# Batched hybrid block: attention, feed-forward layers and a selective state-space scan

A Trainium2 kernel in raw Bass, and a series of changes to it. Each change is traced through the code, then its result is given.

The kernel runs as a software pipeline over eight batches: iteration b carries the attention part of batch b together with the scan part of batch b - 1, and prepares the query, key and value tiles of batch b + 1. Each engine has its own instruction stream in one block, with first and last iterations unrolled and the middle ones in a `Fori` loop. TensorE fills the eight PSUM banks with scores, value products, state transposes and split half-precision products. ScalarE does exponentials, activations and evacuations, VectorE the recurrences, normalisations and accumulations, GPSIMD elementwise work, and the sync queue the loads and stores. Buffers and banks are reused by hand, and counted semaphore waits order every hand-over.

## The inputs

The reference program's inputs, by name, type and shape:

~~~text
L0_attn_a_x: float32 [8, 512, 256]
L0_attn_a_w_qkv: float32 [256, 768]
L0_attn_a_q_scale: float32 [16]
L0_attn_a_k_scale: float32 [16]
L0_attn_a_w_proj: float32 [256, 256]
L0_attn_a_b_proj: float32 [256]
L0_attn_b_W_in: float32 [256, 1024]
L0_attn_b_K_conv: float32 [4, 1, 512]
L0_attn_b_b_conv: float32 [512]
L0_attn_b_W_x: float32 [256, 96]
L0_attn_b_W_dt: float32 [64, 512]
L0_attn_b_b_dt: float32 [512]
L0_attn_b_A_log: float32 [512, 16]
L0_attn_b_D: float32 [512]
L0_attn_b_W_out: float32 [512, 256]
L0_attn_b_b_out: float32 [256]
L0_ffn_W1: float32 [1024, 256]
L0_ffn_b1: float32 [1024]
L0_ffn_W2: float32 [256, 1024]
L0_ffn_b2: float32 [256]
~~~

## The kernel

This version passes the check below. Parts that the changes do not touch are left out, as marked.

~~~python
import numpy as np
import concourse.bass as bass
from concourse import mybir
from contextlib import ExitStack
FP32 = mybir.dt.float32
FP16 = mybir.dt.float16
ALU = mybir.AluOpType
ACT = mybir.ActivationFunctionType
AX = mybir.AxisListType
BATCH, SEQ, DIM = 8, 512, 256
P = 128
TT = SEQ // P
KC = DIM // P
HEADS = 16
HD = DIM // HEADS
HALF = HD // 2
ROWS = 64
D_INNER = 512
DT = D_INNER // P
NS = 16
RANK = 64
XD = RANK + 2 * NS
FF = 1024
FC = FF // P
CONV = 4
PAD = (CONV - 1) // 2
LN_EPS = 1e-5
RMS_EPS = 1e-6
EXP_LN = "natural_log_exp_and_others"
Q_EPS = 1e-5
SHIFT = 3 * HD
GROUP = 4
PSLOTS = 8
ROPE_AT, QK_HIGH_AT = 4, 6
LAG = 2
HSLOTS = 3
LN_BOUND = 256.0
MAX_LOGIT_UNSHIFTED = 60.0
def hybrid_block(nc, t, out, cos_t, sin_t, bt_scratch):
    x_d, y_d = t["L0_attn_a_x"], out
    with ExitStack() as ctx:
        def sb(name, shape, dt=FP32):
            return ctx.enter_context(nc.sbuf_tensor(name, shape, dt))
        def sem(name):
            return ctx.enter_context(nc.semaphore(name))
# ... lines 46 to 55 left out
        w2t = sb("w2t", [P, FC, DIM], FP16)
        bproj = sb("bproj", [P, DIM])
        bout = sb("bout", [P, DIM])
        b2 = sb("b2", [P, DIM])
        b1 = sb("b1", [P, FC])
        bdt = sb("bdt", [P, DT])
        bconv = sb("bconv", [P, DT])
        dskip = sb("dskip", [P, DT])
        kconv = sb("kconv", [P, DT, CONV])
        kmid = sb("kmid", [P, DT])
        aneg = sb("aneg", [P, DT, NS])
        ropec = sb("ropec", [P, 2, TT, HD])
        ropes = sb("ropes", [P, 2, TT, HD])
        identf = sb("identf", [P, P])
        identh = sb("identh", [P, P], FP16)
        sc = sb("sc", [P, 32])
        big_logits = sb("big_logits", [P, 1], mybir.dt.uint32)
        rowmax = sb("rowmax", [P, TT * HEADS])
        ones8 = sb("ones8", [8, P])
# ... lines 75 to 108 left out
        W = TT * SEQ
# ... lines 110 to 120 left out
        LN = {"a": (0, xn, xt_a, (0, 1)), "b": (1, on, xt_b, (4, 5))}
# ... lines 122 to 125 left out
        ldw2 = u[:, :, :].rearrange("p a n -> p (a n)").rearrange("p (c n) -> p c n", c=KC)
        accf = acc[:, :, :].rearrange("p a n -> p (a n)")
        tern1 = accf[:, 0:1024].bitcast(FP16).rearrange("p (f n) -> p f n", f=FC)
        tern2 = accf[:, 1024:2048].bitcast(FP16).rearrange("p (c n) -> p c n", c=KC)
        stmp = du[:, :, :].rearrange("p a n -> p (a n)")
        qsc = sb("qsc", [P, 2, 2, HD])
        ps = ctx.enter_context(nc.psum_tensor("ps", [P, 8, SEQ], FP32))
        psh = [ps[:, i, :].bitcast(FP16) for i in range(8)]
        (A_QKV, A_IN, A_X, G1, G2, MQ, MK, MB, I_QKV, I_IN, I_X, TH1, TH2, NTH1, NTH2, LOGIT, S_H,
         INV_S, EPS_LN, EPS_RMS, IQ, IK, TMP) = range(23)
        def col(i, n=1):
            return sc[:, i:i + n]
        UNITS = 2 * HEADS
        NG = HEADS // GROUP
        PVS = UNITS // GROUP
        def unit(i):
            g, pair, j = i // (2 * GROUP), i // GROUP % 2, i % GROUP
            return g * GROUP + j, 2 * pair
        STATE_BANK = [4, 5, 7]
        Y_BANK = [4, 5, 7, 4]
        QK_BANK = [0, 1, 2, 3, 0, 1, 2, 3]
        V_BANK, QKV_BANK = [2, 2, 3, 3], [0, 1, 2, 3]
        WX_BANK, X_BANK, C_BANK, DT_BANK, RES_BANK = 4, [5, 6, 7, 4], 5, [6, 7, 4, 5], [6, 7, 6, 7]
        n_loads = [0]
        def stand_alone(eng):
            eng.sem_inc(s["waited"], 1)
        def qk_evac(j):
            dst = (qt, kt)[j // 4]
            return dst[:, (j % 4) * 2:(j % 4) * 2 + 2, :], psh[QK_BANK[j]].rearrange("p (a n) -> p a n", a=2)
        def tile_bank(bank, tt):
            return ps[:, bank + tt // 2, (tt % 2) * DIM:(tt % 2 + 1) * DIM]
        def heads_view(flat):
            return flat.rearrange("p (a h d) -> p a h d", a=2 * TT, d=HD)
        names = """ld_w ld_x setup_v setup_p setup_a setup_r setup_t setup_tev setup_ev
                   stats_a mv_a lnv_a rstd_a xn_a xt_a hi_a lo_a stats_b mv_b lnv_b rstd_b xn_b xt_b hi_b lo_b
                   bias_proj bias_f1 bias_f2 bias_out
                   qkv qkv_v qkev vev msq_sq msq_red msq_ln msq_rs qn rot_s ropea roped shifts qhi qlo qktp qkta qktv
                   guard_s guard_m guard_h guard_w guard_t guard_c
                   score prob pv oev otp rden on
                   decay dbu scan htp accd bload0 bload1 bstore
                   ytp yskip y wo woev ontp ocev proj pjev
                   up1 hid1 hhi1 hlo1 down1 fout1 up2 hid2 hhi2 hlo2 down2 fout2
                   xdp xdev ctp cev dtp zc ez lz delta xin mid xcp conv1 conv uu res rescp sres_ du store waited
                   """.split()
        s = {n: sem("s_" + n) for n in names}
        block = ctx.enter_context(nc.Block())
        def iterations(eng, pre, body):
            pre(0)
            body(0, True, False, True)
            with eng.Fori(1, BATCH - 1) as b:
                body(b, True, True, True)
            body(BATCH - 1, True, True, False)
            body(BATCH, False, True, False)
        def ln_set(kind, b):
            if kind == "attn":
                return "a", b if isinstance(b, int) and b < 2 else b * 2 - 2
            if kind == "ffn2":
                return "a", BATCH + b - 1 if isinstance(b, int) and b >= BATCH - 1 else b * 2 + 1
            return "b", b * 2 if kind == "ffn1" else b * 2 + 1
        @block.sync
        def _(sp):
# ... lines 187 to 211 left out
            with nc.allow_non_contiguous_dma(reason="small vectors laid over partitions, once"):
# ... lines 213 to 219 left out
                for dst, src in first + slow:
                    sp.dma_start(dst, src).then_inc(s["ld_w"], 16)
            n_loads[0] = len(first + slow)
            def load_b_row(m, n):
                if n >= 2:
                    sp.wait_ge(s["dbu"], m * NS + n - 1)
                    stand_alone(sp)
                sp.dma_start(bbc[:, n % 2, :], bt_scratch[n, :].partition_broadcast(P)).then_inc(s[("bload0", "bload1")[n % 2]], 16)
            def load_x(b):
                sp.dma_start(xa[:, :, :], x_d[b].rearrange("(a p) n -> p a n", p=P)).then_inc(s["ld_x"], 16)
            def body(b, has_a, has_m, has_next):
                if has_m:
                    for n in range(2, NS):
# ... lines 233 to 237 left out
                if has_a:
                    sp.wait_ge(s["xdev"], b + 1)
                    stand_alone(sp)
                    if has_m:
# ... lines 242 to 265 left out
            def add_bias(dst, bias, kind, b, done):
                st, i = ln_set(kind, b)
                pool.wait_ge(s["xn_" + st], i + 1)
                nc.gpsimd.tensor_tensor(dst[:, :, :], dst[:, :, :],
                                        bias[:, :].unsqueeze(1).to_broadcast([P, TT, DIM]),
                                        ALU.add).then_inc(s[done], 1)
# ... lines 272 to 292 left out
            def pre(b):
                add_bias(xa, bproj, "attn", b, "bias_proj")
                q_k_rotated(b)
# ... lines 296 to 326 left out
        def _(act):
# ... lines 328 to 331 left out
            def ln_scale(kind, b):
                st, i = ln_set(kind, b)
                w = LN[st][0]
                act.wait_ge(s["mv_" + st], i + 1)
                nc.scalar.activation(lnv[:, w, :], mv[:, w, :, 1], ACT.Ln, bias=col(EPS_LN)).then_inc(s["lnv_" + st], 1)
                act.wait_ge(s["lnv_" + st], i + 1)
                nc.scalar.activation(rstd[:, w, :], lnv[:, w, :], ACT.Exp, scale=-0.5).then_inc(s["rstd_" + st], 1)
            def ln_high(kind, b):
                st, i = ln_set(kind, b)
                _, _, xt, (bank, _) = LN[st]
                act.wait_ge(s["xt_" + st], i + 1)
                nc.scalar.activation(xt[:, 0, :, :], ps[:, bank:bank + 2, :], ACT.Copy).then_inc(s["hi_" + st], 1)
            def hidden_chunk(which, i, f):
                bank = (None, 6, 2)[which] + f % 2
                act.wait_ge(s[f"up{which}"], i * FC + f + 1)
                if f >= 4:
                    act.wait_ge(s[f"hlo{which}"], i * FC + f - 3)
                nc.scalar.activation(hid[:, f % 4, :], ps[:, bank, :], ACT.Relu,
                                     bias=b1[:, f:f + 1], scale=col(S_H)).then_inc(s[f"hid{which}"], 1)
                nc.scalar.activation(h_hi[:, f, :], ps[:, bank, :], ACT.Relu,
                                     bias=b1[:, f:f + 1], scale=col(S_H)).then_inc(s[f"hhi{which}"], 1)
            def qkv_out(b, tt):
                q4 = qk.rearrange("p (a b) n -> p a b n", a=2)
                s4 = sq.rearrange("p (a b n) -> p a b n", a=2, b=TT)
                act.wait_ge(s["qkv"], b * TT + tt + 1)
                pq = ps[:, QKV_BANK[tt], :].rearrange("p (a n) -> p a n", a=2)
                nc.scalar.activation(q4[:, :, tt, :], pq, ACT.Copy, scale=col(A_QKV)).then_inc(s["qkev"], 1)
                nc.scalar.activation(s4[:, :, tt, :], pq, ACT.Square, scale=col(A_QKV)).then_inc(s["msq_sq"], 1)
            def rms_scale(b):
                act.wait_ge(s["msq_red"], b + 1)
                nc.scalar.activation(msq[:, :], msq[:, :], ACT.Ln, bias=col(EPS_RMS), scale=1.0 / HD).then_inc(s["msq_ln"], 1)
                act.wait_ge(s["msq_ln"], b + 1)
                nc.scalar.activation(rms[:, :], msq[:, :], ACT.Exp, scale=-0.5).then_inc(s["msq_rs"], 1)
            def qk_high(b):
                act.wait_ge(s["roped"], b + 1)
                for a in range(2):
                    step = 2 - a
                    src = rot[:, a * TT * DIM:(a + 1) * TT * DIM].rearrange("p (h d) -> p h d", d=HD)
                    for c in range(2):
                        o = c * step * HD
                        nc.scalar.activation(qka[:, a, :, o:o + HD], src, ACT.Copy).then_inc(s["qhi"], 1)
            def qk_even(b):
                for j in range(0, 8, 2):
                    act.wait_ge(s["qktp"], b * 8 + j + 1)
                    nc.scalar.activation(*qk_evac(j), ACT.Copy).then_inc(s["qkta"], 1)
            def pre(b):
                ln_scale("attn", b)
                ln_high("attn", b)
                for tt in range(TT):
                    qkv_out(b, tt)
                rms_scale(b)
                qk_high(b)
                qk_even(b)
            def x_out(b, d):
                act.wait_ge(s["xin"], b * DT + d + 1)
                nc.scalar.activation(u[:, d, :], ps[:, X_BANK[d], :], ACT.Copy, scale=kmid[:, d:d + 1]).then_inc(s["mid"], 1)
                nc.scalar.activation(xs[:, d, :], ps[:, X_BANK[d], :], ACT.Copy, scale=col(A_IN)).then_inc(s["xcp"], 1)
            def softplus_exp(b, d):
                act.wait_ge(s["zc"], b * DT + d + 1)
                nc.scalar.activation(zs[:, d, :], zs[:, d, :], ACT.Exp).then_inc(s["ez"], 1)
            def softplus_ln(b):
                for d in range(DT):
                    act.wait_ge(s["ez"], b * DT + d + 1)
                    nc.scalar.activation(zs[:, d, :], zs[:, d, :], ACT.Ln, bias=1.0).then_inc(s["lz"], 1)
            def res_out(b, d):
                act.wait_ge(s["res"], b * DT + d + 1)
                nc.scalar.activation(sres[:, d, :], ps[:, RES_BANK[d], :], ACT.Copy, scale=col(A_IN)).then_inc(s["rescp"], 1)
            def body(b, has_a, has_m, has_next):
                def decays(m, n):
                    if n == 0:
                        act.wait_ge(s["delta"], (m + 1) * DT)
                    if n >= 2:
                        act.wait_ge(s["scan"], m * NS + n - 1)
# ... lines 405 to 408 left out
                def numerators(i):
                    act.wait_ge(s["score"], b * UNITS + i + 1)
                    if i >= PSLOTS:
                        act.wait_ge(s["pv"], b * PVS + (i - PSLOTS) // GROUP + 1)
                    bank = 2 * (i % 2)
                    nc.scalar.activation(prob[:, i % PSLOTS, :, :], ps[:, bank:bank + 2, :], ACT.Exp,
                                         scale=col(LOGIT)).then_inc(s["prob"], 1)
                for n in range(1, NS + LAG):
                    if has_m and n + 1 < NS:
                        decays(b - 1, n + 1)
                    if has_m and n == 1:
                        act.wait_ge(s["rescp"], b * DT)
                        nc.scalar.activation(sres[:, :, :], sres[:, :, :], ACT.Silu).then_inc(s["sres_"], 1)
                        nc.scalar.preload_act_table_set(EXP_LN)
                    if has_a and n >= LAG:
                        numerators(2 * (n - LAG))
                        numerators(2 * (n - LAG) + 1)
                if has_a:
                    act.wait_ge(s["ontp"], b + 1)
                    nc.scalar.activation(oc, ps[:, 4:6, :], ACT.Copy).then_inc(s["ocev"], 1)
                    ln_scale("ffn1", b)
                    ln_high("ffn1", b)
# ... lines 431 to 449 left out
                for f in range(FC):
# ... lines 451 to 453 left out
                        rms_scale(b + 1)
                    if has_a and f == 3:
                        act.wait_ge(s["xdp"], b + 1)
                        if has_m:
                            act.wait_ge(s["bstore"], 16 * b)
                        nc.scalar.activation(xdbl[:, :], ps[0:XD, WX_BANK, :], ACT.Copy, scale=sc[0:XD, A_X:A_X + 1]).then_inc(s["xdev"], 1)
                    if has_a and f in (3, 4):
                        x_out(b, 2 * (f - 3))
                        x_out(b, 2 * (f - 3) + 1)
                    if has_a and f in (6, 7):
                        softplus_exp(b, 2 * (f - 6))
                        softplus_exp(b, 2 * (f - 6) + 1)
                    if has_a and f == 7:
                        softplus_ln(b)
                    if has_next and f == QK_HIGH_AT:
                        qk_high(b + 1)
                    if has_m:
                        hidden_chunk(2, b - 1, f)
                if has_a:
                    for d in range(DT):
                        act.wait_ge(s["conv"], b * DT + d + 1)
                        nc.scalar.activation(u[:, d, :], u[:, d, :], ACT.Silu, bias=bconv[:, d:d + 1]).then_inc(s["uu"], 1)
                    res_out(b, 0)
                    res_out(b, 1)
                    nc.scalar.preload_act_table_set(EXP_LN)
# ... lines 479 to 486 left out
        def _(dve):
# ... lines 488 to 490 left out
            k = [0]
            def link(ins):
                k[0] += 1
                ins.then_inc(s["setup_ev"], 1)
                dve.wait_ge(s["setup_ev"], k[0])
# ... lines 496 to 507 left out
            link(v.tensor_scalar(reddiag[:, 0:8], identf[0:8, 0:8], red[:, 0:1], None, ALU.mult))
            v.tensor_scalar(reddiag[:, 8:16], identf[0:8, 0:8], red[:, 1:2], None, ALU.mult).then_inc(s["setup_v"], 1)
            dve.wait_ge(s["setup_r"], 2)
            link(v.tensor_copy(col(0, 3), ps[:, 1, 0:3]))
# ... lines 512 to 518 left out
            link(v.tensor_scalar(col(LOGIT), col(TMP), float(HD) ** -0.5, None, ALU.mult))
            link(v.tensor_scalar(big_logits[:, :], col(LOGIT), MAX_LOGIT_UNSHIFTED / HD, None, ALU.is_gt))
            link(v.tensor_scalar(col(TH1, 2), col(G1, 2), 1.0 / (FF * DIM), Q_EPS, ALU.mult, ALU.add))
            link(v.tensor_scalar(col(NTH1, 2), col(TH1, 2), -0.5, None, ALU.mult))
            link(v.tensor_scalar(col(TH1, 2), col(TH1, 2), 0.5, None, ALU.mult))
            link(v.tensor_scalar(col(INV_S), col(MB), 1.0 / LN_BOUND, 1.0, ALU.mult, ALU.add))
            link(v.reciprocal(col(S_H), col(INV_S)))
            link(v.tensor_scalar(b1[:, :], b1[:, :], col(S_H), None, ALU.mult))
            for i, src, hi_, lo_ in ((I_QKV, ldq, wqkv_hi, wqkv_lo), (I_IN, ldi, win_hi, win_lo), (I_X, ldx, wx_hi, wx_lo)):
                link(v.tensor_scalar(src, src, col(i), None, ALU.mult))
                link(v.tensor_copy(hi_[:, :, :], src))
                link(v.tensor_tensor(lo_[:, :, :], src, hi_[:, :, :], ALU.subtract))
            for thr, nthr, src, dst in ((TH1, NTH1, ldw1, tern1), (TH2, NTH2, ldw2, tern2)):
                tmp = stmp.rearrange("p (f n) -> p f n", f=src.shape[1])
                link(v.tensor_scalar(tmp, src, col(nthr), None, ALU.is_lt))
                link(v.scalar_tensor_tensor(dst, src, col(thr), tmp, ALU.is_gt, ALU.subtract))
            for a in range(2):
                for tab, w in ((ropec, 0), (ropes, 1)):
                    link(v.tensor_scalar(qsc[:, a, w, :], qsc[:, a, w, :], col(IQ + a), None, ALU.mult))
                    link(v.tensor_tensor(tab[:, a, :, :], tab[:, a, :, :],
                                         qsc[:, a, w, :].unsqueeze(1).to_broadcast([P, TT, HD]), ALU.mult))
            link(v.tensor_scalar(kmid[:, :], kconv[:, :, PAD], col(A_IN), None, ALU.mult))
            dve.wait_ge(s["setup_a"], 1)
            v.tensor_scalar(aneg[:, :, :], aneg[:, :, :], -1.0, None, ALU.mult).then_inc(s["setup_v"], 1)
            for f in range(8):
                dve.wait_ge(s["setup_t"], f + 1)
                if f < 4:
                    dst = w1t[:, f // 2, (f % 2) * 512:(f % 2) * 512 + 512]
                    v.tensor_copy(dst, psh[f][:, 0:512]).then_inc(s["setup_tev"], 1)
                else:
                    g = f - 4
# ... lines 550 to 552 left out
            def guard(b):
# ... lines 554 to 558 left out
                dve.wait_ge(s["guard_m"], (b + 1) * n)
                v.tensor_scalar(qka[:, 0, :, SHIFT], rowmax[:, :], -1.0, None, ALU.mult).then_inc(s["guard_h"], 1)
                dve.wait_ge(s["guard_h"], b + 1)
                v.scalar_tensor_tensor(qka[:, 0, :, SHIFT + 1], rowmax[:, :], -1.0, qka[:, 0, :, SHIFT],
                                       ALU.mult, ALU.subtract).then_inc(s["guard_w"], 1)
                for j in range(4):
                    dve.wait_ge(s["guard_t"], b * 4 + j + 1)
                    v.tensor_copy(*qk_evac(j)).then_inc(s["guard_c"], 1)
            def ln_stats(kind, b, src):
                st, i = ln_set(kind, b)
                w = LN[st][0]
# ... lines 570 to 576 left out
                ins.then_inc(s["mv_" + st], 1)
            def ln_norm(kind, b, src):
                st, i = ln_set(kind, b)
                w, rows, _, _ = LN[st]
                dve.wait_ge(s["rstd_" + st], i + 1)
                for tt in range(TT):
                    ins = v.tensor_scalar(rows[:, tt, :], src[:, tt, :], mv[:, w, tt, 0:1], rstd[:, w, tt:tt + 1],
                                          ALU.subtract, ALU.mult)
                ins.then_inc(s["xn_" + st], 1)
            def ln_low(kind, b):
                st, i = ln_set(kind, b)
                _, _, xt, (bank, _) = LN[st]
                dve.wait_ge(s["hi_" + st], i + 1)
                v.tensor_tensor(xt[:, 1, :, :], ps[:, bank:bank + 2, :], xt[:, 0, :, :], ALU.subtract).then_inc(s["lo_" + st], 1)
            def hidden_low(which, i, f):
                dve.wait_ge(s[f"hhi{which}"], i * FC + f + 1)
                v.tensor_tensor(h_lo[:, f, :], hid[:, f % 4, :], h_hi[:, f, :], ALU.subtract).then_inc(s[f"hlo{which}"], 1)
            def ffn_out(which, i, rows, bias):
                dve.wait_ge(s[f"down{which}"], i + which)
                dve.wait_ge(s[bias], i + 1)
                for tt in range(TT):
                    v.scalar_tensor_tensor(rows[:, tt, :], tile_bank((None, 4, 0)[which], tt), col(INV_S), rows[:, tt, :],
                                           ALU.mult, ALU.add).then_inc(s[f"fout{which}"], 1)
            def scan_step(m, n):
                dve.wait_ge(s["decay"], m * NS + n + 1)
                dve.wait_ge(s["dbu"], m * NS + n + 1)
                flat = hst[:, n % HSLOTS, :, :].rearrange("p d t -> p (d t)")
                v.tensor_tensor_scan(flat, decay[:, n % 2, :, :].rearrange("p d t -> p (d t)"), flat, 0.0,
                                     ALU.mult, ALU.add).then_inc(s["scan"], 1)
            def acc_step(m, n):
                for tt in range(TT):
                    dve.wait_ge(s["htp"], (m * NS + n) * TT + tt + 1)
                    src = ps[:, STATE_BANK[(n * TT + tt) % 3], :]
                    if n == 0:
                        ins = v.tensor_scalar(acc[:, tt, :], src, ctok[:, tt, n:n + 1], None, ALU.mult)
                    else:
                        ins = v.scalar_tensor_tensor(acc[:, tt, :], src, ctok[:, tt, n:n + 1], acc[:, tt, :],
                                                     ALU.mult, ALU.add)
                    ins.then_inc(s["accd"], 1)
            def group_out(b, g):
                dve.wait_ge(s["pv"], b * PVS + 2 * g + 2)
                if g >= 1:
                    dve.wait_ge(s["otp"], b * NG + g)
                v.tensor_copy(ot, ps[:, 6, :]).then_inc(s["oev"], 1)
            def group_norm(b, g):
                dve.wait_ge(s["otp"], b * NG + g + 1)
                o4 = ps[:, 6, :].rearrange("p (t j r) -> p t j r", t=TT, j=GROUP)
                v.reciprocal(rden[:, :, :], o4[:, :, :, HD]).then_inc(s["rden"], 1)
                dve.wait_ge(s["rden"], b * NG + g + 1)
                v.tensor_tensor(on[:, :, g * GROUP * HD:(g + 1) * GROUP * HD].rearrange("p t (j d) -> p t j d", j=GROUP),
                                o4[:, :, :, 0:HD], rden[:, :, :].unsqueeze(3).to_broadcast([P, TT, GROUP, HD]),
                                ALU.mult).then_inc(s["on"], 1)
            def values_out(b):
                for tt in range(TT):
                    dve.wait_ge(s["qkv_v"], b * TT + tt // 2 * 2 + 2)
                    v.tensor_scalar(vaug[:, tt, :, 0:HD], tile_bank(V_BANK[0], tt).rearrange("p (h d) -> p h d", d=HD),
                                    col(A_QKV), None, ALU.mult).then_inc(s["vev"], 1)
            def mean_squares(b):
                dve.wait_ge(s["msq_sq"], (b + 1) * TT)
                v.tensor_reduce(msq[:, :], sq.rearrange("p (a d) -> p a d", d=HD), AX.X, ALU.add).then_inc(s["msq_red"], 1)
            def rope_cos(b):
                dve.wait_ge(s["qn"], b + 1)
                v.tensor_tensor(heads_view(sq), heads_view(qn),
                                ropec[:, :, :, :].rearrange("p a b d -> p (a b) d").unsqueeze(2)
                                .to_broadcast([P, 2 * TT, HEADS, HD]), ALU.mult).then_inc(s["ropea"], 1)
            def qk_low(b):
                dve.wait_ge(s["qhi"], 4 * (b + 1))
                for a in range(2):
                    o = (1 + a) * HD
                    src = rot[:, a * TT * DIM:(a + 1) * TT * DIM].rearrange("p (h d) -> p h d", d=HD)
                    v.tensor_tensor(qka[:, a, :, o:o + HD], src, qka[:, a, :, 0:HD], ALU.subtract).then_inc(s["qlo"], 1)
            def qk_odd(b):
                for j in range(1, 8, 2):
                    dve.wait_ge(s["qktp"], b * 8 + j + 1)
                    v.tensor_copy(*qk_evac(j)).then_inc(s["qktv"], 1)
            def qk_guard(b):
                with dve.If(need_max == 1):
                    guard(b)
                with dve.Else():
                    dve.sem_inc(s["waited"], 1)
            def pre(b):
                dve.wait_ge(s["ld_x"], 16 * (b + 1))
                ln_stats("attn", b, xa)
                ln_norm("attn", b, xa)
                ln_low("attn", b)
                values_out(b)
                mean_squares(b)
                rope_cos(b)
                qk_low(b)
                qk_odd(b)
                qk_guard(b)
            def conv_tile(b, d):
                dve.wait_ge(s["mid"], b * DT + d + 1)
                dve.wait_ge(s["xcp"], b * DT + d + 1)
                others = [j for j in range(CONV) if j != PAD]
                for i, j in enumerate(others):
                    if i > 0:
                        dve.wait_ge(s["conv1"], (b * DT + d) * (len(others) - 1) + i)
                    o = j - PAD
                    to, frm = slice(max(0, -o), SEQ - max(0, o)), slice(max(0, o), SEQ + min(0, o))
                    v.scalar_tensor_tensor(u[:, d, to], xs[:, d, frm], kconv[:, d, j:j + 1], u[:, d, to], ALU.mult,
                                           ALU.add).then_inc(s["conv1"] if i + 1 < len(others) else s["conv"], 1)
            def body(b, has_a, has_m, has_next):
                m = b - 1
                for n in range(NS + 1 + LAG):
                    k = n - LAG
                    if has_m and 0 < n < NS:
                        scan_step(m, n)
                    if has_a and k > GROUP and k % GROUP == 1:
                        group_out(b, k // GROUP - 1)
                    if has_m and 0 < n <= NS:
                        acc_step(m, n - 1)
                    if has_a and k > GROUP and k % GROUP == 2:
                        group_norm(b, k // GROUP - 1)
                    if has_m and n == NS + 1:
                        for d in range(DT):
                            dve.wait_ge(s["ytp"], m * DT + d + 1)
                            v.scalar_tensor_tensor(ybuf[:, d, :], u[:, d, :], dskip[:, d:d + 1], ps[:, Y_BANK[d], :],
                                                   ALU.mult, ALU.add).then_inc(s["yskip"], 1)
                if has_a:
                    group_out(b, NG - 1)
# ... lines 698 to 737 left out
                if has_m:
                    ln_low("ffn2", b)
                if has_a:
                    ln_norm("scan", b, xb)
                for f in range(FC):
                    if has_a and f == 2:
                        ln_low("scan", b)
                    if has_next and f == 2:
                        mean_squares(b + 1)
                    if has_next and f == ROPE_AT:
                        rope_cos(b + 1)
                    if has_a and f in (3, 4):
                        conv_tile(b, f - 3)
                    if has_a and f == 5:
                        dve.wait_ge(s["ctp"], b + 1)
                        v.tensor_copy(ctok[:, :, :], ps[:, C_BANK, :].rearrange("p (t r) -> p t r", t=TT)[:, :, RANK + NS:XD]).then_inc(s["cev"], 1)
                    if has_a and f in (5, 6):
                        for d in range(2 * (f - 5), 2 * (f - 5) + 2):
                            dve.wait_ge(s["dtp"], b * DT + d + 1)
                            v.tensor_scalar(zs[:, d, :], ps[:, DT_BANK[d], :], bdt[:, d:d + 1], 30.0, ALU.add, ALU.min).then_inc(s["zc"], 1)
                    if has_a and f in (5, 6):
                        conv_tile(b, f - 3)
                    if has_a and f == 7:
                        for d in range(DT):
                            dve.wait_ge(s["lz"], b * DT + d + 1)
                            v.scalar_tensor_tensor(delta[:, d, :], ps[:, DT_BANK[d], :], bdt[:, d:d + 1], zs[:, d, :],
                                                   ALU.add, ALU.max).then_inc(s["delta"], 1)
                    if has_m:
                        hidden_low(2, m, f)
                if has_a:
                    for d in range(DT):
                        dve.wait_ge(s["delta"], b * DT + d + 1)
                        dve.wait_ge(s["uu"], b * DT + d + 1)
                        v.tensor_tensor(du[:, d, :], delta[:, d, :], u[:, d, :], ALU.mult).then_inc(s["du"], 1)
                if has_next:
                    qk_low(b + 1)
# ... lines 774 to 782 left out
        def _(pe):
# ... lines 784 to 824 left out
            def ln_transposes(kind, b):
                st, i = ln_set(kind, b)
                _, rows, _, banks = LN[st]
                pe.wait_ge(s["xn_" + st], i + 1)
                for c in range(KC):
                    for tt in range(TT):
                        ins = tp(ps[:, banks[c], tt * P:(tt + 1) * P], rows[:, tt, c * P:(c + 1) * P], identf[:, :])
                ins.then_inc(s["xt_" + st], 1)
            def ln_done(kind, b):
                st, i = ln_set(kind, b)
                pe.wait_ge(s["lo_" + st], i + 1)
# ... lines 836 to 875 left out
            def v_tiles(b):
                ln_done("attn", b)
                for tt in range(TT):
                    split_mm(tile_bank(V_BANK[0], tt), xt_a, wqkv_hi, wqkv_lo, False, slice(tt * P, (tt + 1) * P),
                             slice(2 * DIM, 3 * DIM)).then_inc(s["qkv_v"], 1)
            def qk_tile(b, tt):
                if tt >= 2:
                    pe.wait_ge(s["vev"], b * TT + 2 * (tt - 1))
                split_mm(ps[:, QKV_BANK[tt], :], xt_a, wqkv_hi, wqkv_lo, False, slice(tt * P, (tt + 1) * P),
                         slice(0, 2 * DIM)).then_inc(s["qkv"], 1)
# ... lines 886 to 898 left out
            def pre(b):
                ln_transposes("attn", b)
                v_tiles(b)
                for tt in range(TT):
                    qk_tile(b, tt)
                qk_transposes(b)
            def body(b, has_a, has_m, has_next):
                m = b - 1
                def scores(i):
                    h, k0 = unit(i)
                    r, hp = (h % 2) * ROWS, h // 2
                    if i >= 2:
                        pe.wait_ge(s["prob"], b * UNITS + i - 1)
                    for kk in range(2):
                        ins = mm(ps[:, 2 * (i % 2) + kk, :], kt[r:r + ROWS, hp, (k0 + kk) * P:(k0 + kk + 1) * P],
                                 qt[r:r + ROWS, hp, :], start=True, stop=True)
                    ins.then_inc(s["score"], 1)
                def values(k, kk):
                    g, pair = k // 2, k % 2
                    kc = 2 * pair + kk
                    if has_m and kc == 0 and g == 0:
                        pe.wait_ge(s["rescp"], b * DT)
                    if kc == 0 and g >= 1:
                        pe.wait_ge(s["on"], b * NG + g)
                    if kk == 0:
                        pe.wait_ge(s["prob"], b * UNITS + GROUP * (k + 1))
                    for j in range(GROUP):
                        ins = mm(ps[32 * j:32 * j + 32, 6, :], vaug[:, kc, g * GROUP + j, :],
                                 prob[:, (k * GROUP + j) % PSLOTS, kk, :], start=(kc == 0), stop=(kc == TT - 1))
                    if kk == 1:
                        ins.then_inc(s["pv"], 1)
                def out_rows(g):
                    pe.wait_ge(s["oev"], b * NG + g + 1)
                    for tt in range(TT):
                        ins = tp(ps[:, 6, tt * P:(tt + 1) * P], ot[:, tt * P:(tt + 1) * P], identf[:, :])
                    ins.then_inc(s["otp"], 1)
                def states(n, tiles):
                    if n == 0:
                        pe.wait_ge(s["delta"], b * DT)
                        pe.wait_ge(s["cev"], b)
                    pe.wait_ge(s["scan"], m * NS + n + 1)
                    for tt in tiles:
                        j = n * TT + tt
                        if j == 2:
                            pe.wait_ge(s["rescp"], b * DT)
                        if j >= 3:
                            pe.wait_ge(s["accd"], m * NS * TT + j - 2)
                        for d in range(DT):
                            ins = tp(ps[:, STATE_BANK[j % 3], d * P:(d + 1) * P], hst[:, n % HSLOTS, d, tt * P:(tt + 1) * P], identf[:, :])
                        ins.then_inc(s["htp"], 1)
                def y_transposes(tiles):
                    pe.wait_ge(s["accd"], b * NS * TT)
                    for d in tiles:
                        if d >= 3:
                            pe.wait_ge(s["yskip"], m * DT + d - 2)
                        for tt in range(TT):
                            ins = tp(ps[:, Y_BANK[d], tt * P:(tt + 1) * P], acc[:, tt, d * P:(d + 1) * P], identf[:, :])
                        ins.then_inc(s["ytp"], 1)
                def w_out(tt):
                    if tt == 0:
                        pe.wait_ge(s["y"], b * DT)
                    for d in range(DT):
                        ins = mm(tile_bank(2, tt), ybuf[:, d, tt * P:(tt + 1) * P], wout[:, d, :],
                                 start=(d == 0), stop=(d == DT - 1))
                    ins.then_inc(s["wo"], 1)
                for n in range(NS + 1 + LAG):
# ... lines 965 to 967 left out
                        pv = 2 * (k // GROUP)
                    if has_a and k > 0 and k % GROUP == 0:
                        pv = 2 * (k // GROUP) - 1
                    if has_m and n == NS + 1:
                        y_transposes((0, 1))
                    if has_a and 0 <= k < NS:
                        scores(2 * k)
                    if has_m and n < NS:
                        states(n, (0, 1))
                    if has_m and n == NS + 1:
                        y_transposes((2, 3))
                    if has_a and 0 <= k < NS:
                        scores(2 * k + 1)
                    if pv is not None:
                        values(pv, 0)
                        values(pv, 1)
                    if has_m and n < NS:
                        states(n, (2, 3))
                    if has_a and k > GROUP and k % GROUP == 1:
                        out_rows(k // GROUP - 1)
                if has_m:
                    w_out(0)
                if has_a:
                    out_rows(NG - 1)
                if has_a:
                    pe.wait_ge(s["on"], (b + 1) * NG)
                    if has_m:
                        pe.wait_ge(s["yskip"], b * DT)
                    for c in range(KC):
                        for tt in range(TT):
                            ins = tp(ps[:, 4 + c, tt * P:(tt + 1) * P], on[:, tt, c * P:(c + 1) * P], identf[:, :])
                    ins.then_inc(s["ontp"], 1)
                if has_m:
                    w_out(1)
                if has_a:
                    pe.wait_ge(s["ocev"], b + 1)
                    for tt in range(TT):
                        for c in range(KC):
                            ins = mm(tile_bank(6, tt), oc[:, c, tt * P:(tt + 1) * P], wproj[:, c, :],
                                     start=(c == 0), stop=(c == KC - 1))
                        ins.then_inc(s["proj"], 1)
                if has_m:
                    w_out(2)
                    w_out(3)
                if has_a:
                    ln_transposes("ffn1", b)
                    qkv = {4: [lambda: ln_transposes("attn", b + 1)], 6: [lambda: v_tiles(b + 1)],
                           7: [lambda: qk_tile(b + 1, 0)], 8: [lambda: qk_tile(b + 1, 1)],
                           9: [lambda: qk_tile(b + 1, 2)]}
                    ffn(1, b, "ffn1", b, qkv if has_next else {})
                    if has_next:
                        qk_tile(b + 1, 3)
                if has_m:
# ... lines 1021 to 1026 left out
                def w_x():
                    ln_done("scan", b)
                    split_mm(ps[0:XD, WX_BANK, :], xt_b, wx_hi, wx_lo, True, every, slice(0, XD)).then_inc(s["xdp"], 1)
                def w_in_x(d):
                    if X_BANK[d] == WX_BANK:
                        pe.wait_ge(s["xdev"], b + 1)
                    split_mm(ps[:, X_BANK[d], :], xt_b, win_hi, win_lo, True, every,
                             slice(d * P, (d + 1) * P)).then_inc(s["xin"], 1)
                def w_in_res(d):
                    if d < 2:
                        pe.wait_ge(s["delta"], b * DT + d + 1)
                    else:
                        pe.wait_ge(s["rescp"], b * DT + d - 1)
                    split_mm(ps[:, RES_BANK[d], :], xt_b, win_hi, win_lo, True, every,
                             slice(D_INNER + d * P, D_INNER + (d + 1) * P)).then_inc(s["res"], 1)
                def c_rows():
                    pe.wait_ge(s["xcp"], b * DT + 1)
                    for tt in range(TT):
                        ins = tp(ps[:, C_BANK, tt * P:tt * P + XD], xdbl[:, tt * P:(tt + 1) * P], identf[0:XD, 0:XD])
                    ins.then_inc(s["ctp"], 1)
                def w_dt(d):
                    if d < DT - 1:
                        pe.wait_ge(s["xcp"], b * DT + d + 2)
                    else:
                        pe.wait_ge(s["cev"], b + 1)
                    mm(ps[:, DT_BANK[d], :], wdt[:, d * P:(d + 1) * P], xdbl[0:RANK, :], start=True,
                       stop=True).then_inc(s["dtp"], 1)
                scan_in = {2: [lambda: ln_transposes("scan", b)], 3: [w_x, lambda: w_in_x(0), lambda: w_in_x(1)],
                           4: [lambda: w_in_x(2), lambda: w_in_x(3)], 5: [c_rows, lambda: w_dt(0), lambda: w_dt(1)],
# ... lines 1056 to 1071 left out
_INS = ['L0_attn_a_x', 'L0_attn_a_w_qkv', 'L0_attn_a_q_scale', 'L0_attn_a_k_scale', 'L0_attn_a_w_proj',
# ... lines 1073 to 1075 left out
def rope_tables():
    import numpy as _np
    freqs = (1.0 / _np.float32(2500) ** (_np.arange(HALF, dtype=_np.float32) / HALF)).astype(_np.float32)
    angle = _np.outer(_np.arange(SEQ, dtype=_np.float32), freqs).astype(_np.float32).astype(_np.float64)
    cos, sin = _np.cos(angle), _np.sin(angle)
    return (_np.concatenate([cos, cos], 1).astype(_np.float32), _np.concatenate([-sin, sin], 1).astype(_np.float32))
def kernel(**inputs):
# ... lines 1083 to 1087 left out
    for name in _INS:
        a = _np.ascontiguousarray(inputs[name])
        arrays["in_" + name] = a
        aps[name] = nc.dram_tensor("in_" + name, a.shape, mybir.dt.from_np(a.dtype), kind="ExternalInput").ap()
    tables = []
    for name, a in zip(("rope_cos", "rope_sin"), rope_tables()):
        arrays[name] = a
        tables.append(nc.dram_tensor(name, a.shape, mybir.dt.from_np(a.dtype), kind="ExternalInput").ap())
    bt = nc.dram_tensor("b_rows", (NS, SEQ), FP32, kind="Internal").ap()
    out = nc.dram_tensor("out_0", (BATCH, SEQ, DIM), FP32, kind="ExternalOutput").ap()
# ... lines 1098 to 1101 left out
~~~

## The check

Each version is built for the chip and then run in the instruction-level simulator with its race detector on. The run must end, and the outputs must be finite and agree with the reference within bounds. A version can fail by a data race (a PSUM bank conflict among them), a semaphore race, a deadlock, NaN or inf, wrong values, a read of memory that it has not written, or a refusal by the build. The simulator fills memory that was never written with NaN and refuses most reads of bytes that still belong to an earlier tile.

## Change 1, to the kernel above

This one passes the check and is taken as given; some later changes start from it.

~~~diff
--- before.py
+++ after.py
@@ -31,7 +31,8 @@
 SHIFT = 3 * HD
 GROUP = 4
 PSLOTS = 8
-ROPE_AT, QK_HIGH_AT = 4, 6
+QK_HIGH_AT = 6
+ROPE_AT = 4
 LAG = 2
 HSLOTS = 3
 LN_BOUND = 256.0
@@ -62,7 +63,6 @@
         bconv = sb("bconv", [P, DT])
         dskip = sb("dskip", [P, DT])
         kconv = sb("kconv", [P, DT, CONV])
-        kmid = sb("kmid", [P, DT])
         aneg = sb("aneg", [P, DT, NS])
         ropec = sb("ropec", [P, 2, TT, HD])
         ropes = sb("ropes", [P, 2, TT, HD])
@@ -132,7 +132,7 @@
         ps = ctx.enter_context(nc.psum_tensor("ps", [P, 8, SEQ], FP32))
         psh = [ps[:, i, :].bitcast(FP16) for i in range(8)]
         (A_QKV, A_IN, A_X, G1, G2, MQ, MK, MB, I_QKV, I_IN, I_X, TH1, TH2, NTH1, NTH2, LOGIT, S_H,
-         INV_S, EPS_LN, EPS_RMS, IQ, IK, TMP) = range(23)
+         INV_S, EPS_LN, EPS_RMS, IQ, IK, TMP, R0, R1) = range(25)
         def col(i, n=1):
             return sc[:, i:i + n]
         UNITS = 2 * HEADS
@@ -165,7 +165,7 @@
                    decay dbu scan htp accd bload0 bload1 bstore
                    ytp yskip y wo woev ontp ocev proj pjev
                    up1 hid1 hhi1 hlo1 down1 fout1 up2 hid2 hhi2 hlo2 down2 fout2
-                   xdp xdev ctp cev dtp zc ez lz delta xin mid xcp conv1 conv uu res rescp sres_ du store waited
+                   xdp xdev ctp cev dtp zc ez lz delta xin xcp conv1 conv uu res rescp sres_ du store waited
                    """.split()
         s = {n: sem("s_" + n) for n in names}
         block = ctx.enter_context(nc.Block())
@@ -384,7 +384,6 @@
                 qk_even(b)
             def x_out(b, d):
                 act.wait_ge(s["xin"], b * DT + d + 1)
-                nc.scalar.activation(u[:, d, :], ps[:, X_BANK[d], :], ACT.Copy, scale=kmid[:, d:d + 1]).then_inc(s["mid"], 1)
                 nc.scalar.activation(xs[:, d, :], ps[:, X_BANK[d], :], ACT.Copy, scale=col(A_IN)).then_inc(s["xcp"], 1)
             def softplus_exp(b, d):
                 act.wait_ge(s["zc"], b * DT + d + 1)
@@ -525,6 +524,7 @@
             link(v.reciprocal(col(S_H), col(INV_S)))
             link(v.tensor_scalar(b1[:, :], b1[:, :], col(S_H), None, ALU.mult))
             for i, src, hi_, lo_ in ((I_QKV, ldq, wqkv_hi, wqkv_lo), (I_IN, ldi, win_hi, win_lo), (I_X, ldx, wx_hi, wx_lo)):
+                n = src.shape[1] * src.shape[2]
                 link(v.tensor_scalar(src, src, col(i), None, ALU.mult))
                 link(v.tensor_copy(hi_[:, :, :], src))
                 link(v.tensor_tensor(lo_[:, :, :], src, hi_[:, :, :], ALU.subtract))
@@ -537,7 +537,6 @@
                     link(v.tensor_scalar(qsc[:, a, w, :], qsc[:, a, w, :], col(IQ + a), None, ALU.mult))
                     link(v.tensor_tensor(tab[:, a, :, :], tab[:, a, :, :],
                                          qsc[:, a, w, :].unsqueeze(1).to_broadcast([P, TT, HD]), ALU.mult))
-            link(v.tensor_scalar(kmid[:, :], kconv[:, :, PAD], col(A_IN), None, ALU.mult))
             dve.wait_ge(s["setup_a"], 1)
             v.tensor_scalar(aneg[:, :, :], aneg[:, :, :], -1.0, None, ALU.mult).then_inc(s["setup_v"], 1)
             for f in range(8):
@@ -666,12 +665,11 @@
                 qk_odd(b)
                 qk_guard(b)
             def conv_tile(b, d):
-                dve.wait_ge(s["mid"], b * DT + d + 1)
                 dve.wait_ge(s["xcp"], b * DT + d + 1)
+                v.tensor_scalar(u[:, d, :], xs[:, d, :], kconv[:, d, PAD:PAD + 1], None, ALU.mult).then_inc(s["conv1"], 1)
                 others = [j for j in range(CONV) if j != PAD]
                 for i, j in enumerate(others):
-                    if i > 0:
-                        dve.wait_ge(s["conv1"], (b * DT + d) * (len(others) - 1) + i)
+                    dve.wait_ge(s["conv1"], (b * DT + d) * len(others) + i + 1)
                     o = j - PAD
                     to, frm = slice(max(0, -o), SEQ - max(0, o)), slice(max(0, o), SEQ + min(0, o))
                     v.scalar_tensor_tensor(u[:, d, to], xs[:, d, frm], kconv[:, d, j:j + 1], u[:, d, to], ALU.mult,
@@ -682,10 +680,10 @@
                     k = n - LAG
                     if has_m and 0 < n < NS:
                         scan_step(m, n)
+                    if has_m and 0 < n <= NS:
+                        acc_step(m, n - 1)
                     if has_a and k > GROUP and k % GROUP == 1:
                         group_out(b, k // GROUP - 1)
-                    if has_m and 0 < n <= NS:
-                        acc_step(m, n - 1)
                     if has_a and k > GROUP and k % GROUP == 2:
                         group_norm(b, k // GROUP - 1)
                     if has_m and n == NS + 1:
@@ -976,19 +974,22 @@
                         states(n, (0, 1))
                     if has_m and n == NS + 1:
                         y_transposes((2, 3))
+                    if pv is not None:
+                        values(pv, 0)
                     if has_a and 0 <= k < NS:
                         scores(2 * k + 1)
-                    if pv is not None:
-                        values(pv, 0)
-                        values(pv, 1)
                     if has_m and n < NS:
                         states(n, (2, 3))
+                    if pv is not None:
+                        values(pv, 1)
                     if has_a and k > GROUP and k % GROUP == 1:
                         out_rows(k // GROUP - 1)
                 if has_m:
                     w_out(0)
                 if has_a:
                     out_rows(NG - 1)
+                if has_m:
+                    w_out(1)
                 if has_a:
                     pe.wait_ge(s["on"], (b + 1) * NG)
                     if has_m:
@@ -998,7 +999,7 @@
                             ins = tp(ps[:, 4 + c, tt * P:(tt + 1) * P], on[:, tt, c * P:(c + 1) * P], identf[:, :])
                     ins.then_inc(s["ontp"], 1)
                 if has_m:
-                    w_out(1)
+                    w_out(2)
                 if has_a:
                     pe.wait_ge(s["ocev"], b + 1)
                     for tt in range(TT):
@@ -1007,7 +1008,6 @@
                                      start=(c == 0), stop=(c == KC - 1))
                         ins.then_inc(s["proj"], 1)
                 if has_m:
-                    w_out(2)
                     w_out(3)
                 if has_a:
                     ln_transposes("ffn1", b)
~~~

## Change 2, on top of change 1

~~~diff
--- before.py
+++ after.py
@@ -31,7 +31,7 @@
 SHIFT = 3 * HD
 GROUP = 4
 PSLOTS = 8
-QK_HIGH_AT = 6
+QK_HIGH_AT = 7
 ROPE_AT = 4
 LAG = 2
 HSLOTS = 3
@@ -742,10 +742,10 @@
                         ln_low("scan", b)
                     if has_next and f == 2:
                         mean_squares(b + 1)
+                    if has_a and 3 <= f < 3 + DT:
+                        conv_tile(b, f - 3)
                     if has_next and f == ROPE_AT:
                         rope_cos(b + 1)
-                    if has_a and f in (3, 4):
-                        conv_tile(b, f - 3)
                     if has_a and f == 5:
                         dve.wait_ge(s["ctp"], b + 1)
                         v.tensor_copy(ctok[:, :, :], ps[:, C_BANK, :].rearrange("p (t r) -> p t r", t=TT)[:, :, RANK + NS:XD]).then_inc(s["cev"], 1)
@@ -753,8 +753,6 @@
                         for d in range(2 * (f - 5), 2 * (f - 5) + 2):
                             dve.wait_ge(s["dtp"], b * DT + d + 1)
                             v.tensor_scalar(zs[:, d, :], ps[:, DT_BANK[d], :], bdt[:, d:d + 1], 30.0, ALU.add, ALU.min).then_inc(s["zc"], 1)
-                    if has_a and f in (5, 6):
-                        conv_tile(b, f - 3)
                     if has_a and f == 7:
                         for d in range(DT):
                             dve.wait_ge(s["lz"], b * DT + d + 1)
@@ -972,6 +970,8 @@
                         scores(2 * k)
                     if has_m and n < NS:
                         states(n, (0, 1))
+                    if has_a and k > GROUP and k % GROUP == 2:
+                        out_rows(k // GROUP - 1)
                     if has_m and n == NS + 1:
                         y_transposes((2, 3))
                     if pv is not None:
@@ -982,8 +982,6 @@
                         states(n, (2, 3))
                     if pv is not None:
                         values(pv, 1)
-                    if has_a and k > GROUP and k % GROUP == 1:
-                        out_rows(k // GROUP - 1)
                 if has_m:
                     w_out(0)
                 if has_a:
~~~

The change sets `QK_HIGH_AT` to 7, runs one `conv_tile` per chunk ahead of `rope_cos`, and moves `out_rows` to the step where `k % GROUP == 2`. Two things are to be checked: whether `out_rows` raises `otp` before `values` on the next group waits for `on`, and whether each `conv_tile(b, d)` runs exactly once, with `xcp` able to arrive by then.

At k = 6, n = 8, TensorE runs `out_rows(0)` before `values(pv, 0)`. It waits for `oev` at b * 4 + 1, raised by `group_out(b, 0)` in VectorE's step 7, and raises `otp`. `group_norm(b, 0)`, in VectorE's step 8, takes that count and raises `on`. The first `values` call that awaits `on` has pv = 2. It also needs the batch's twelfth `prob`, hence unit 11, whose `scores(2 * k + 1)` at k = 5 stands after `values(pv, 0)`. So pv 2 belongs to k = 6 or 7, behind `out_rows(0)`. Groups 1 and 2 follow at k = 10 and 14, group 3 after the loop: `otp` comes first each time.

`3 <= f < 3 + DT` gives d = 0 to 3 in chunks 3 to 6, and both older calls are removed, so each tile runs once. Tile d waits for `xcp` at b * 4 + d + 1. ScalarE raises the first two counts in chunk 3 and the other two in chunk 4. Reaching them takes `hidden_chunk` 0 to 3, which have no `hlo2` wait, so every count can arrive.

Verdict: it passes the check.

Result: the version passed the check.

## Change 3, on top of change 1

~~~diff
--- before.py
+++ after.py
@@ -459,6 +459,8 @@
                     if has_a and f in (3, 4):
                         x_out(b, 2 * (f - 3))
                         x_out(b, 2 * (f - 3) + 1)
+                    if has_next and f == QK_HIGH_AT:
+                        qk_high(b + 1)
                     if has_a and f in (6, 7):
                         softplus_exp(b, 2 * (f - 6))
                         softplus_exp(b, 2 * (f - 6) + 1)
@@ -972,6 +974,8 @@
                         scores(2 * k)
                     if has_m and n < NS:
                         states(n, (0, 1))
+                    if has_a and k > GROUP and k % GROUP == 2:
+                        out_rows(k // GROUP - 1)
                     if has_m and n == NS + 1:
                         y_transposes((2, 3))
                     if pv is not None:
@@ -982,8 +986,6 @@
                         states(n, (2, 3))
                     if pv is not None:
                         values(pv, 1)
-                    if has_a and k > GROUP and k % GROUP == 1:
-                        out_rows(k // GROUP - 1)
                 if has_m:
                     w_out(0)
                 if has_a:
~~~

The change inserts a `qk_high(b + 1)` call before `softplus_exp` and moves the looped `out_rows` call from `k % GROUP == 1` to `k % GROUP == 2`, before `values`. Two things are to be checked: whether `out_rows` raises `otp` before `values` on the next group waits for `on`, and whether `qk_high` adds exactly four to `qhi` per batch, as the wait in `qk_low` assumes.

At k = 6, `out_rows(0)` stands before `values(pv, 0)` and needs `oev` at b * 4 + 1, raised by `group_out(b, 0)` in VectorE's step n = 7. Its `otp` lets `group_norm(b, 0)` raise `on` in step n = 8. `values(2, 0)`, the first to await `on`, needs unit 11, scored at k = 5 after that step's `values(pv, 0)`; it therefore follows `out_rows(0)`. The looped call at `k % GROUP == 1` is removed. This place holds.

Two lines `if has_next and f == QK_HIGH_AT:` now stand in ScalarE's chunk 6, so `qk_high(b + 1)` is called twice. Both calls write `qka[:, 0, :, 0:HD]` first, and their only wait is the same `roped` count. Between them `softplus_exp` waits for `zc`, raised by VectorE. Nothing orders the second write after the first: a data race in the first body.

Both copies carry the same `rot` values, so that overlap alone breaks only the simulator's rule. The count is a second fault, met later: `qhi` is 4 after `pre(0)` and 12 after the first body, already the 12 that `qk_low(2)` awaits.

Verdict: it fails with a data race.

Result: the version failed with a data race.

~~~text
RaceCondition: Single-core race (core 0)
WRITE(arena) without proper synchronization with prior op WRITE(arena) which is Activation instruction #96, but this WRITE is only synchronized with Activation instructions through #94.
Prior Instruction I-882 : ACT Activation wait:S[s_roped]>=2 out=[dt.float16@arena_set:[[16384, 128], [64, 64], [1, 16]]] in=[dt.float32@arena_set+6144:[[8192, 128], [1, 1024]], 0, 1, 0] func=ActivationFunctionType.Copy  update:S[s_qhi]++1
Current Instruction I-891 : ACT Activation wait:S[s_roped]>=2 out=[dt.float16@arena_set:[[16384, 128], [64, 64], [1, 16]]] in=[dt.float32@arena_set+6144:[[8192, 128], [1, 1024]], 0, 1, 0] func=ActivationFunctionType.Copy  update:S[s_qhi]++1
~~~

## Change 4, on top of change 2

~~~diff
--- before.py
+++ after.py
@@ -742,10 +742,10 @@
                         ln_low("scan", b)
                     if has_next and f == 2:
                         mean_squares(b + 1)
-                    if has_a and 3 <= f < 3 + DT:
-                        conv_tile(b, f - 3)
                     if has_next and f == ROPE_AT:
                         rope_cos(b + 1)
+                    if has_a and f in (3, 4):
+                        conv_tile(b, f - 3)
                     if has_a and f == 5:
                         dve.wait_ge(s["ctp"], b + 1)
                         v.tensor_copy(ctok[:, :, :], ps[:, C_BANK, :].rearrange("p (t r) -> p t r", t=TT)[:, :, RANK + NS:XD]).then_inc(s["cev"], 1)
@@ -753,6 +753,8 @@
                         for d in range(2 * (f - 5), 2 * (f - 5) + 2):
                             dve.wait_ge(s["dtp"], b * DT + d + 1)
                             v.tensor_scalar(zs[:, d, :], ps[:, DT_BANK[d], :], bdt[:, d:d + 1], 30.0, ALU.add, ALU.min).then_inc(s["zc"], 1)
+                    if has_a and f in (5, 6):
+                        conv_tile(b, f - 3)
                     if has_a and f == 7:
                         for d in range(DT):
                             dve.wait_ge(s["lz"], b * DT + d + 1)
~~~

The change puts `rope_cos` back before `conv_tile` and splits the convolution calls between chunks 3 and 4 and, after the `zc` writes, chunks 5 and 6. Two things are to be checked: whether `conv_tile(b, d)` runs exactly once for every `d`, and whether the `qn`, `ctp` and `dtp` waits now ahead of those calls can be met without the `conv` increments behind them.

The first call, `f in (3, 4)`, gives d = 0 and 1; the second, `f in (5, 6)` after the `zc` writes, gives d = 2 and 3. The line `3 <= f < 3 + DT` is removed. Each tile raises `conv` once, so a batch adds 4, matching the ScalarE waits `b * DT + d + 1`.

Behind `qn` now stands `conv_tile(b, 1)`, behind `ctp` and the first two `dtp` counts `conv_tile(b, 2)`, behind the last two `conv_tile(b, 3)`. ScalarE awaits `conv` in its `uu` loop, after all chunks. `rms_scale(b + 1)`, on the way to `qn`, is inside the chunk loop and needs `msq_red`, from `mean_squares` in VectorE's chunk 2.

`c_rows` waits for `xcp` at b * 4 + 1, and `w_dt(0)`, `w_dt(1)`, `w_dt(2)` at b * 4 + 2, 3 and 4; `x_out` raises these in ScalarE's chunks 3 and 4. `w_dt(3)` waits for `cev`, which VectorE raises in chunk 5 before its `dtp` waits. All three semaphores can therefore rise before the delayed `conv` counts.

Verdict: it passes the check.

Result: the version passed the check.

## Change 5, on top of change 2

~~~diff
--- before.py
+++ after.py
@@ -742,10 +742,10 @@
                         ln_low("scan", b)
                     if has_next and f == 2:
                         mean_squares(b + 1)
-                    if has_a and 3 <= f < 3 + DT:
-                        conv_tile(b, f - 3)
                     if has_next and f == ROPE_AT:
                         rope_cos(b + 1)
+                    if has_a and f in (3, 4):
+                        conv_tile(b, f - 3)
                     if has_a and f == 5:
                         dve.wait_ge(s["ctp"], b + 1)
                         v.tensor_copy(ctok[:, :, :], ps[:, C_BANK, :].rearrange("p (t r) -> p t r", t=TT)[:, :, RANK + NS:XD]).then_inc(s["cev"], 1)
@@ -753,6 +753,8 @@
                         for d in range(2 * (f - 5), 2 * (f - 5) + 2):
                             dve.wait_ge(s["dtp"], b * DT + d + 1)
                             v.tensor_scalar(zs[:, d, :], ps[:, DT_BANK[d], :], bdt[:, d:d + 1], 30.0, ALU.add, ALU.min).then_inc(s["zc"], 1)
+                    if has_a and f in (5, 6):
+                        conv_tile(b, f - 3)
                     if has_a and f == 7:
                         for d in range(DT):
                             dve.wait_ge(s["lz"], b * DT + d + 1)
@@ -996,9 +998,8 @@
                         for tt in range(TT):
                             ins = tp(ps[:, 4 + c, tt * P:(tt + 1) * P], on[:, tt, c * P:(c + 1) * P], identf[:, :])
                     ins.then_inc(s["ontp"], 1)
-                if has_m:
-                    w_out(2)
-                if has_a:
+                    if has_m:
+                        w_out(0)
                     pe.wait_ge(s["ocev"], b + 1)
                     for tt in range(TT):
                         for c in range(KC):
@@ -1006,7 +1007,8 @@
                                      start=(c == 0), stop=(c == KC - 1))
                         ins.then_inc(s["proj"], 1)
                 if has_m:
-                    w_out(3)
+                    for tt in range(1 if has_a else 0, TT):
+                        w_out(tt)
                 if has_a:
                     ln_transposes("ffn1", b)
                     qkv = {4: [lambda: ln_transposes("attn", b + 1)], 6: [lambda: v_tiles(b + 1)],
~~~

The change splits the `conv_tile` calls around the `zc` writes and replaces the later `w_out(2)` and `w_out(3)` calls with `w_out(0)` and a loop over remaining tiles. Two things are to be checked: whether `conv_tile(b, d)` runs exactly once for every `d`, and whether each `w_out(tt)` runs exactly once per pass, so `wo` rises by `TT`.

`f in (3, 4)` calls `conv_tile` for d = 0 and 1, and `f in (5, 6)` for d = 2 and 3, with the old line removed. Each tile runs once, so `conv` rises by 4 and this place holds.

The calls `w_out(0)` after the step loop and `w_out(1)` after `out_rows(NG - 1)` are untouched. With `w_out(0)` after `ontp` and `range(1, TT)` after the projection, TensorE issues tiles 0, 1, 0, 1, 2, 3: `wo` rises by 6, not `TT` = 4. `tile_bank(2, tt)` puts tiles 0 and 1 in the two halves of bank 2.

In pass m = 0 the first two calls bring `wo` to 2, with bank 2 complete, so a reader of tile 0 that counts the bank's two tiles may start. That reader is on another engine, since the Trainium skill, "PSUM — Partial Sum Buffer", gives TensorE no PSUM read. The second `w_out(1)` then writes bank 2 again; `w_out` awaits only `y`, at tt = 0, a count already reached. Nothing orders the write against the read of the bank's other half, so the two can collide: a data race.

Verdict: it fails with a data race.

Result: the version failed with a data race.

~~~text
PsumBankConflict: PSUM bank conflict (core 0): DVE READ(ps) and the earlier PE WRITE(ps) both use PSUM bank 2, partitions 0-31, and nothing orders them: the earlier instruction is PE instruction #1056 and engine DVE is only synchronized with PE instructions through #1052. Two engines may not access one 2048-byte PSUM bank within the same 32-partition quadrant at the same time, reads included and whether or not their bytes overlap (here partitions 0-127 on PE and 0-127 on DVE): the bank is one single-ported RAM per partition and the hardware does not arbitrate. On trn2 the NEFF runs to completion and NRT reports TRAINIUM_NC_ERROR_TYPE_PSUM_COLLISION (NRT_EXEC_COMPLETED_WITH_ERR, code 1004), a colliding read can return corrupted data and a colliding Activation or DVE write is mostly dropped; measured for every pairing of a PE write, an Activation read or write and a DVE read or write in one block, clean across quadrants and across banks. Order the two with a semaphore wait, or put them on different banks. (neuron-cc's scheduler fences such pairs, in a pass concourse does not run; Tile serializes the accesses to each PSUM bank.)
[cut]
~~~

## Change 6, on top of change 2

~~~diff
--- before.py
+++ after.py
@@ -31,7 +31,7 @@
 SHIFT = 3 * HD
 GROUP = 4
 PSLOTS = 8
-QK_HIGH_AT = 7
+QK_HIGH_AT = 6
 ROPE_AT = 4
 LAG = 2
 HSLOTS = 3
@@ -742,10 +742,10 @@
                         ln_low("scan", b)
                     if has_next and f == 2:
                         mean_squares(b + 1)
-                    if has_a and 3 <= f < 3 + DT:
-                        conv_tile(b, f - 3)
                     if has_next and f == ROPE_AT:
                         rope_cos(b + 1)
+                    if has_a and f in (3, 4):
+                        conv_tile(b, f - 3)
                     if has_a and f == 5:
                         dve.wait_ge(s["ctp"], b + 1)
                         v.tensor_copy(ctok[:, :, :], ps[:, C_BANK, :].rearrange("p (t r) -> p t r", t=TT)[:, :, RANK + NS:XD]).then_inc(s["cev"], 1)
~~~

The change sets `QK_HIGH_AT` to 6, moves `conv_tile` after `rope_cos`, and narrows its condition to `f in (3, 4)`. Two things are to be checked: whether `conv_tile(b, d)` still runs for every `d` below `DT`, so `conv` reaches each count the `uu` step awaits, and whether `roped` can arrive for `qk_high(b + 1)` in chunk 6 without a circular wait.

`f in (3, 4)` with `conv_tile(b, f - 3)` covers d = 0 and 1; the replaced line `3 <= f < 3 + DT` covered 0 to 3. Each tile raises `conv` once, at its last tap, so batch 0 brings it to 2. After its chunk loop ScalarE waits for `conv` at 1, 2, 3 and 4 before the `Silu` of each d, and the third wait is not met.

`rope_cos(b + 1)` in chunk 4 now precedes `conv_tile(b, 1)` and follows, of the tiles, only `conv_tile(b, 0)`, which needs `xcp` from ScalarE's chunk 3. `ropea` is thus issued without anything from chunk 6, and `qk_high(b + 1)` there closes no circle.

ScalarE holds at `conv` 3 with `uu` at 2. VectorE, at d = 2 of its `du` loop, waits for `uu` 3. The next `conv` increment would be in `conv_tile(1, 0)`, in VectorE's next body, behind that wait. TensorE's `w_in_res(2)` waits for `rescp` 1, which `res_out(0)` raises behind ScalarE's `uu` loop. Nothing can advance, so the kernel deadlocks.

Verdict: it deadlocks.

Result: the version deadlocked.

~~~text
DeadlockException: Deadlock detected!
simulate(): machine quiescent with 42 timeline(s) still parked — deadlock:
  core 0 I-105: parked on SemWait { wait: SyncWait { sync_type: semaphore, id: 161, ant_name: Some("s_dbu"), wait_mode: sem_ge_reg, wait_value: None, wait_reg: Some("SP_tmp_102") }, receive_overhead_ns: 0 }
  core 0 I-2315: parked on SemWait { wait: SyncWait { sync_type: semaphore, id: 202, ant_name: Some("s_uu"), wait_mode: sem_ge_imm, wait_value: Some(3), wait_reg: None }, receive_overhead_ns: 7 }
  core 0 I-2317: parked on DeviceAcquire { device: Engine { engine: DVE, component: WAIT_STAGE }, role: OTHER, parts: DeviceParts { mask: 65535, mode: 0 } }
[cut]
~~~
